# A change to a kernel

A Trainium2 kernel in raw Bass. Each change is traced through the code before it is run; then its result is given, and at the end why.

## The inputs

From the reference program:

~~~python
kernel_name = 'mk_decoder_preln_d1_seqx_r4_9d57a5'
~~~

The reference program's inputs, by name, type and shape:

~~~text
x: float32 [8, 256, 1024]
ctx_4096: float32 [8, 256, 1024]
L0_attn_Win: float32 [128, 1024]
L0_attn_bin: float32 [128]
L0_attn_ln1_w: float32 [4, 128]
L0_attn_ln1_b: float32 [4, 128]
L0_attn_phz_re: float32 [4, 128]
L0_attn_phz_im: float32 [4, 128]
L0_attn_lc_re: float32 [4, 128]
L0_attn_lc_im: float32 [4, 128]
L0_attn_sc_lin: float32 [4, 128]
L0_attn_ln2_w: float32 [4, 128]
L0_attn_ln2_b: float32 [4, 128]
L0_attn_W1: float32 [4, 512, 128]
L0_attn_b1: float32 [4, 512]
L0_attn_W2: float32 [4, 128, 512]
L0_attn_b2: float32 [4, 128]
L0_attn_lnl_w: float32 [128]
L0_attn_lnl_b: float32 [128]
L0_attn_Wout: float32 [1024, 128]
L0_attn_bout: float32 [1024]
L0_xattn_conv_w: float32 [1, 2, 7]
L0_xattn_bn_gamma: float32 [1]
L0_xattn_bn_beta: float32 [1]
L0_ffn_gate_w: float32 [1024, 8]
L0_ffn_expert_w: float32 [8, 1024, 1024]
~~~

## The kernel

This version passes the check below. Parts that the changes do not touch are left out, as marked.

~~~python
from contextlib import ExitStack
import concourse.bass as bass
from concourse import mybir
F32 = mybir.dt.float32
I32 = mybir.dt.int32
U32 = mybir.dt.uint32
BF16 = mybir.dt.bfloat16
ALU = mybir.AluOpType
ACT = mybir.ActivationFunctionType
AX = mybir.AxisListType
ds = bass.ds
P = 128
# ... lines 13 to 19 left out
def decoder_kernel(nc, x, ctx_map, w_in, b_in, ln1_w, ln1_b, phz_re, phz_im, lc_re, lc_im, sc_lin, ln2_w, ln2_b,
                   w1, b1, w2, b2, lnl_w, lnl_b, w_out, b_out, conv_w, bn_gamma, bn_beta, gate_w, expert_w, out):
    B, S, D = x.shape
# ... lines 23 to 26 left out
    N = B * S
    NT = N // P
    KD = D // P
# ... lines 30 to 51 left out
    with ctx:
# ... lines 53 to 145 left out
        ln_var = sem("ln_var")
        ln_rstd = sem("ln_rstd")
        ln_out = sem("ln_out")
        norm_at = [late[:, 2 * D - (2 - m) * 5 * NT:2 * D - (1 - m) * 5 * NT] for m in range(2)]
        JUNK = D + BANK + P // 2
        assert JUNK + S <= 2 * D - 10 * NT
        def mean_of(m, t):
            return norm_at[m][:, 2 * t:2 * t + 1]
        def mean_all(m):
            return norm_at[m][:, 0:2 * NT].rearrange("p (t a) -> p t a", a=2)[:, :, 0]
        def ve_all(m):
            return norm_at[m][:, 2 * NT:3 * NT]
        def rs_all(m):
            return norm_at[m][:, 3 * NT:4 * NT]
        def rstd_of(m, t):
            return rs_all(m)[:, t:t + 1]
        def back_of(m, t):
            return norm_at[m][:, 4 * NT + t:4 * NT + t + 1]
        def ln_stats(dve, m, t):
            v = nc.vector
            u, n = t % TPC, m * NT + t + 1
            v.bn_stats(st6[:, u, 0:6], X[:, t, 0:BANK])
            v.bn_stats(st6[:, u, 6:12], X[:, t, BANK:D]).then_inc(ln_stat, 1)
            hold(dve, ln_stat, n)
            v.bn_aggr(norm_at[m][:, 2 * t:2 * t + 2], st6[:, u, :]).then_inc(ln_mean, 1)
            dve.wait_ge(ln_mean, n)
            v.tensor_scalar(ve_all(m)[:, t:t + 1], norm_at[m][:, 2 * t + 1:2 * t + 2], EPS, None, ALU.add).then_inc(ln_var, 1)
        def ln_pow(pool, m, t):
            pool.wait_ge(ln_var, m * NT + t + 1)
            nc.gpsimd.tensor_tensor(rstd_of(m, t), ve_all(m)[:, t:t + 1], neg_half[:, 0:1], ALU.pow).then_inc(ln_rstd, 1)
        def products(pe, t):
            for n in range(2):
                to = bank[2 + 2 * (t % 2) + n][:, :]
                cols = slice(n * BANK, (n + 1) * BANK)
                if t >= 2:
                    pe.wait_ge(x1_done, 2 * (t - 2) + n + 1)
                nc.tensor.matmul(to, yn[:, t * P:(t + 1) * P], wout_t[:, cols], start=True, stop=False)
                nc.tensor.matmul(to, b_rows, b_part[:, cols], start=False, stop=False)
                pe.wait_ge(x_in[t % RQ], IN_EMBED + (t // RQ) * 16 + 16)
                nc.tensor.matmul(to, ident[:, :], X[:, t, cols], start=False, stop=True).then_inc(o2_mm, 1)
        def rows(act, t):
            for n in range(2):
                hold(act, o2_mm, 2 * t + n + 1)
                nc.scalar.copy(X[:, t, n * BANK:(n + 1) * BANK], bank[2 + 2 * (t % 2) + n][:, :]).then_inc(x1_done, 1)
        VISITS = NL * CH
        FINAL = VISITS + CH
        QUICK = 2
        WINDOW = 8 * QUICK
        LOW, HIGH = -0.5, 0.0
        AIM = KS - WINDOW / 2 + 0.5
        AIM_S = 2 * AIM - S
# ... lines 197 to 204 stand in the diff
            n = 1
            for d in shape:
                n *= d
            so += n
            assert so <= 8192
            names = "abcd"[:len(shape)]
            return Tf[:, so - n:so].rearrange(f"p ({' '.join(names)}) -> p {' '.join(names)}", **dict(zip(names, shape)))
        cT = [Xf[:, 8192 + b * KD * S:8192 + (b + 1) * KD * S].rearrange("p (k s) -> p k s", k=KD) for b in range(KEPT - 1)] + [in_sel(KD, S)]
        tabf = tab.rearrange("p k l s -> p (k l s)")
        finf = fin[:, :, :].rearrange("p a n -> p (a n)")
        ROOMS = [[Xf[:, 2 * D:3 * D], Xf[:, 3 * D:4 * D]], [tabf[:, 0:D], tabf[:, D:2 * D]], [win_t.rearrange("p k m -> p (k m)"), finf]]
        def cin(b, h):
            return ROOMS[0 if b < 2 else 1 + b % 2][h]
        RING = KD
        Mw = M[:, :, :].rearrange("p k n -> p (k n)").bitcast(F32)
        x_t = [Xf[:, e * D:(e + 1) * D].rearrange("p (k n) -> p k n", k=KD) for e in range(2)]
        wo_raw, wo_t = Xf[:, 4 * D:5 * D], Xf[:, 5 * D:6 * D]
        tab_pool, tab_dve, win_cent = sem("tab_pool"), sem("tab_dve"), sem("win_cent")
        emb_tp, emb_tpev, emb_mm, emb_ev = (sem(n) for n in ("emb_tp", "emb_tpev", "emb_mm", "emb_ev"))
        e_stat, e_mean, e_ve, e_rt, e_bc, e_bcs, e_h = (sem(n) for n in ("e_stat", "e_mean", "e_ve", "e_rt", "e_bc", "e_bcs", "e_h"))
        wo_tp, wo_ev, wo_set, bo_mm = (sem(n) for n in ("wo_tp", "wo_ev", "wo_set", "bo_mm"))
        TABLE_STEPS = 1 + 11 * (NT // 2)
        assert S == 1 << (NT // 2)
        def x_row(t):
            return Mw[:, (t % RING) * D:(t % RING + 1) * D]
        w = in_sel(2, HT, S)
        w1s = [in_sel(FF) for _ in range(2)]
        w2c = [in_sel(FT, P) for _ in range(2)]
        cs = [in_sel(P) for _ in range(2)]
        b1f = [in_sel(FT) for _ in range(2)]
        st_c, mv_c = in_sel(KD, 6), in_sel(KD, 2)
        dev, t_lo, t_hi, width, t_1, t_2, s_lo, s_hi, s_1, s_2, rise, inv, miss, side, rank, thr = (
            [in_sel(KD) for _ in range(2)] for _ in range(16))
        c_low, c_width, c_one, c_aim, c_inv = (in_sel(KD) for _ in range(5))
        top16 = [in_sel(KD, WINDOW) for _ in range(2)]
        chosen = in_sel(KD, WINDOW)
        m_cnt, off = in_sel(B * KD), in_sel(B * KD)
        off_any, off_one = in_sel(1), in_sel(1)
        off_i = sb("off_i", [P, 1], I32)
        ctx_in = [[sem(f"ctx_in{u}{h}") for h in range(CT)] for u in range(2)]
        ctx_tp, ctx_set, c_stat, c_mean, sel_pool = (sem(n) for n in ("ctx_tp", "ctx_set", "c_stat", "c_mean", "sel_pool"))
        t0_set, s0_sum, t1_set, s1_sum, t2_set, s2_sum, w_set = (sem(n) for n in (
            "t0_set", "s0_sum", "t1_set", "s1_sum", "t2_set", "s2_sum", "w_set"))
        round_max, round_rep, picked, masked_out, off_set, off_mm = (sem(n) for n in (
            "round_max", "round_rep", "picked", "masked_out", "off_set", "off_mm"))
        hid = Xf[:, 0:2 * FT * CW].rearrange("p (q t n) -> p q t n", q=2, t=FT)
        a_buf = Xf[:, 4096:6144]
        b_buf = Xf[:, 6144:8192]
        yn, sq = natf[:, 0:N], natf[:, N:2 * N]
        BC1, BC2, ZB, OB, HD, SMALL, TURN = 0, 1, 2, 3, (4, 5), 6, 7
        w1_in, w2_in = sem("w1_in"), sem("w2_in")
# ... lines 256 to 275 left out
        def batch_at(s, after):
            b, h = divmod(s - FIRST - after, 2)
            return (b, h) if 0 <= b < B else (None, h)
        def starts(s, after):
            b, h = batch_at(s, after)
            return b if h == 0 else None
        def prepared(s):
            p, step = divmod(s + 3, CH)
            return [(0, 0), (0, 1), (0, 2)] if s == -2 else [(p, step)] if 0 < p < NL and step < 3 else []
        with nc.Block() as block:
# ... lines 286 to 346 left out
            def _(pool):
# ... lines 348 to 388 left out
                def first_thresholds(b):
                    e = b % 2
                    pool.wait_ge(c_mean, b * KD + KD)
                    chain(dev[e], mv_c[:, :, 1], pos_half[:, 0:KD], ALU.pow)
                    chain(t_lo[e], dev[e], c_low, ALU.mult)
                    chain(t_lo[e], t_lo[e], mv_c[:, :, 0], ALU.subtract)
                    chain(width[e], dev[e], c_width, ALU.mult)
                    chain(t_hi[e], t_lo[e], width[e], ALU.add)
                    chained(t0_set)
                def third_threshold(b):
                    e = b % 2
                    pool.wait_ge(s0_sum, b * (2 * KD) + 2 * KD)
                    chain(rise[e], s_hi[e], s_lo[e], ALU.subtract)
                    chain(inv[e], rise[e], rise[e], ALU.mult)
                    chain(inv[e], inv[e], c_one, ALU.add)
                    chain(inv[e], inv[e], c_inv, ALU.pow)
                    chain(inv[e], inv[e], rise[e], ALU.mult)
                    chain(miss[e], c_aim, s_lo[e], ALU.subtract)
                    chain(miss[e], miss[e], width[e], ALU.mult)
                    chain(miss[e], miss[e], inv[e], ALU.mult)
                    chain(t_1[e], t_lo[e], miss[e], ALU.add)
                    chained(t1_set)
                def other_end(b):
                    e = b % 2
                    pool.wait_ge(s1_sum, b * KD + KD)
                    hold(pool, sel_pool, n_chain[0])
                    g.tensor_scalar(side[e], s_1[e], AIM_S, None, ALU.is_le).then_inc(sel_pool, 1)
                    n_chain[0] += 1
                    chain(rise[e], rise[e], side[e], ALU.mult)
                    chain(rise[e], rise[e], s_lo[e], ALU.add)
                    chain(rise[e], rise[e], s_1[e], ALU.subtract)
                    chain(width[e], width[e], side[e], ALU.mult)
                    chain(width[e], width[e], t_lo[e], ALU.add)
                    chain(width[e], width[e], t_1[e], ALU.subtract)
                def last_threshold(b):
                    e = b % 2
                    chain(inv[e], rise[e], rise[e], ALU.mult)
                    chain(inv[e], inv[e], c_one, ALU.add)
                    chain(inv[e], inv[e], c_inv, ALU.pow)
                    chain(rise[e], rise[e], inv[e], ALU.mult)
                    chain(rise[e], rise[e], width[e], ALU.mult)
                    chain(miss[e], c_aim, s_1[e], ALU.subtract)
                    chain(miss[e], miss[e], rise[e], ALU.mult)
                    chain(t_2[e], t_1[e], miss[e], ALU.add)
                    chained(t2_set)
                g.memset(ident[:, :], 0.0).then_inc(const_ready, 1)
                g.memset(ones[:, :], 1.0).then_inc(const_ready, 1)
                g.memset(ewide[:, :], 0.0).then_inc(const_ready, 1)
                g.memset(inv_col[:, :], 1.0 / P).then_inc(const_ready, 1)
                g.memset(neg_half[:, :], -0.5).then_inc(const_ready, 1)
                g.memset(pos_half[:, :], 0.5).then_inc(const_ready, 1)
                g.memset(upto_neg[:, :], 0.0).then_inc(const_ready, 1)
                pool.wait_ge(const_ready, 7)
                g.affine_select(out=ident[:, :], in_=ident[:, :], compare_op=ALU.not_equal, fill=1.0, base=0,
                                pattern=[[-1, P]], channel_multiplier=1).then_inc(const_ready, 1)
                g.affine_select(out=upto_neg[:, :], in_=upto_neg[:, :], compare_op=ALU.is_gt, fill=-1.0, base=0,
                                pattern=[[1, P]], channel_multiplier=-1).then_inc(const_ready, 1)
                g.affine_select(out=ewide[:, :], in_=ewide[:, :], compare_op=ALU.not_equal, fill=1.0, base=-(P + HALF),
                                pattern=[[1, 3 * P + TAPS - 1]], channel_multiplier=-1).then_inc(const_ready, 1)
                g.iota(io_lane, [[1, P]], base=0, channel_multiplier=0).then_inc(const_ready, 1)
                g.iota(io_slot, [[1, SLOTS]], base=0, channel_multiplier=0).then_inc(const_ready, 1)
                g.iota(io_rev, [[0, NT], [-1, E]], base=E, channel_multiplier=0).then_inc(const_ready, 1)
                g.iota(io_step, [[0, E], [P, NT]], base=0, channel_multiplier=0).then_inc(const_ready, 1)
                g.iota(io_tok, [[P, NT]], base=1, channel_multiplier=1).then_inc(const_ready, 1)
                g.iota(io_spare, [[0, 1]], base=N + 1, channel_multiplier=1).then_inc(const_ready, 1)
                g.iota(io_part, [[0, 1]], base=0, channel_multiplier=1).then_inc(const_ready, 1)
                g.memset(cos_t[:, :, 0:1], 1.0)
                g.memset(sin_t[:, :, 0:1], 0.0).then_inc(tab_pool, 1)
                pool.wait_ge(set_dve, 17)
                g.tensor_tensor(tmp[:, 8, :], tmp[:, 6, :], pos_half[:, 0:NL], ALU.pow).then_inc(set_pool, 1)
                g.tensor_tensor(tmp[:, 9, :], tmp[:, 6, :], neg_half[:, 0:NL], ALU.pow).then_inc(set_pool, 1)
                for dst, val in ((c_low, LOW), (c_width, HIGH - LOW), (c_one, 1.0), (c_aim, AIM_S), (c_inv, -1.0)):
                    ins = g.memset(dst, val)
                ins.then_inc(sel_pool, 1)
                pool.wait_ge(set_dve, 20)
                for s in range(FIRST, SLOTS_END):
                    if 0 <= s + 4 < CH:
                        power_x(s + 4)
                    if s < -1:
                        for m in range(*((0, 4), (4, 7), (7, 8))[s + 4]):
# ... lines 469 to 489 stand in the diff
                def turn_free():
                    for done, n in in_turn[0]:
                        pe.wait_ge(done, n)
                def variance(v, first, done):
                    for i in range(TPC):
                        mm = nc.tensor.matmul(var_at(v, first)[:, i:i + 1], chunk(sq, v)[:, i * P:(i + 1) * P], inv_col[:, :], start=True, stop=True)
                    mm.then_inc(done, 1)
                def spread(v, to, done):
                    for i in range(TPC):
                        mm = nc.tensor.matmul(bank[to][:, i * P:(i + 1) * P], rs[:, v % CH, i:i + 1].to_broadcast([P, P]), ident[:, :], start=True, stop=True)
                    mm.then_inc(done, 1)
                def var_first(v):
                    pe.wait_ge(sq1, v + 1)
                    if v >= 1:
                        pe.wait_ge(ve1, v)
                    if 3 <= v < VISITS + 3:
                        pe.wait_ge(ve2, v - 2)
                    if v >= 1:
                        pe.wait_ge(b1_set, min(max(v - 2, 0) // CH, NL - 1) + 1)
                    variance(v, True, var1)
                def spread_first(v):
                    pe.wait_ge(rt1, v + 1)
                    if v >= 1:
                        pe.wait_ge(yn1, v)
                    else:
                        pe.wait_ge(wo_set, 4)
                    spread(v, BC1, bc1)
                def var_second(v):
                    pe.wait_ge(sq2, v + 1)
                    pe.wait_ge(ve1, v + 3)
                    variance(v, False, var2)
                def spread_second(v):
                    pe.wait_ge(rt2, v + 1)
                    if v >= 1:
                        pe.wait_ge(yn2, v)
                    spread(v, BC2, bc2)
                def z(v):
                    pe.wait_ge(cs_set, v // CH + 1)
                    pe.wait_ge(a_back, v + 1)
                    pe.wait_ge(b_back, v + 1)
                    if v >= 1:
                        pe.wait_ge(h_mid, v)
                    nc.tensor.matmul(bank[ZB][:, :], cs[v // CH % 2], chunk(a_buf, v), start=True, stop=False)
                    nc.tensor.matmul(bank[ZB][:, :], cs[v // CH % 2], chunk(b_buf, v), start=False, stop=True).then_inc(z_mm, 1)
                def hidden(v):
                    pe.wait_ge(w1_s, v // CH + 1)
                    pe.wait_ge(yn2, v + 1)
                    for t in range(FT):
                        if v * FT + t >= 2:
                            pe.wait_ge(hid_act, v * FT + t - 1)
# ... lines 540 to 597 left out
                def embedded(t):
                    q, u = divmod(t, TPC)
# ... lines 600 to 627 left out
                for s in range(FIRST, SLOTS_END):
                    b0, h0 = batch_at(s, 0)
# ... lines 630 to 655 left out
                    if b0 is not None:
# ... lines 657 to 661 left out
                    if b0 is not None:
# ... lines 663 to 676 left out
            def _(act):
# ... lines 678 to 696 left out
                def count(b, at, sums, done, first, last):
                    for i in range(first, last):
                        out_ = unread[:, i, :] if b == 0 and done is not s2_sum else signs(b, i)
                        a.activation(out_, tile_y(b, i), ACT.Sign, bias=at[b % 2][:, i:i + 1], accum_out=sums[b % 2][:, i:i + 1]).then_inc(done, 1)
                def count_low(b, first, last):
                    hold(act, t0_set, b + 1)
                    count(b, t_lo, s_lo, s0_sum, first, last)
                def count_high(b, first, last):
                    hold(act, s0_sum, b * (2 * KD) + KD + first)
                    count(b, t_hi, s_hi, s0_sum, first, last)
                def count_third(b, first, last):
                    hold(act, t1_set, b + 1)
                    hold(act, s0_sum, b * (2 * KD) + 2 * KD)
                    count(b, t_1, s_1, s1_sum, first, last)
                def count_last(b, first, last):
                    hold(act, t2_set, b + 1)
                    hold(act, s1_sum, b * KD + KD)
                    if b >= 2:
                        hold(act, picked, 4 * (b - 1))
                    count(b, t_2, s_2, s2_sum, first, last)
                def prepare(p, step):
                    if step == 0:
                        act.wait_ge(w1_s, p + 1)
                        if p > 0:
                            hold(act, b1_mm, p)
                        a.copy(w1u, bank[TURN][:, :]).then_inc(w1_u, 1)
                    if step == 1:
                        if p >= 2:
                            hold(act, o_mm, (p - 1) * CH)
                        act.wait_ge(w2_tp, p + 1)
                        a.copy(w2c[p % 2].rearrange("p t m -> p (t m)"), bank[TURN][:, :]).then_inc(w2_set, 1)
                def x_copies(q):
                    for t in range(q * TPC, (q + 1) * TPC):
                        for h in range(2):
                            if t >= 2:
                                act.wait_ge(emb_mm, t - 1)
                            act.wait_ge(emb_tp, 2 * t + h + 1)
                            a.copy(x_t[t % 2][:, 4 * h:4 * h + 4, :], bank[HD[h]][:, :].rearrange("p (k n) -> p k n", k=4)).then_inc(emb_tpev, 1)
                    act.wait_ge(e_bc, q + 1)
                    a.copy(chunk(sq, q), bank[ZB][:, :]).then_inc(e_bcs, 1)
                act.wait_ge(set_pe, 3)
                for n in range(2):
                    a.copy(win_t[:, 4 * n:4 * n + 4, :].rearrange("p k m -> p (k m)"), bank[2 + n][:, :]).then_inc(set_act, 1)
                act.wait_ge(set_dve, 18)
                a.activation(layer_par[:, :, RHO], tmp[:, 10, :], ACT.Tanh).then_inc(set_act, 1)
                for s in range(FIRST, SLOTS_END):
                    b0, h0 = batch_at(s, 0)
                    if 0 <= s + 4 < CH:
                        x_copies(s + 4)
                    if s == -4:
                        act.wait_ge(wo_tp, 1)
                        for n in range(2):
                            a.copy(wo_t[:, n * BANK:(n + 1) * BANK], bank[n][:, :]).then_inc(wo_ev, 1)
                    if s < 0:
                        if 0 <= s + 2:
                            silu(s + 2)
                        copies(b0, 2 * h0)
                        act.wait_ge(emb_ev, s + 5)
                        square(s + 4, sq1)
                        copies(b0, 2 * h0 + 1)
                        for p, step in prepared(s):
                            prepare(p, step)
                        if starts(s, 3) is not None:
                            count_low(starts(s, 3), 0, KD)
                        continue
                    if s == 0:
                        act.wait_ge(h_mid, s + 1)
                        square(s, sq2)
                        count_high(0, 0, KD)
                        silu(s + 2)
# ... lines 767 to 792 stand in the diff
                        act.wait_ge(h_out, s)
                        square(s - 1, sq1)
                    if b0 is not None:
# ... lines 796 to 801 stand in the diff
            def _(dve):
                v_ = nc.vector
                def turn_in(v):
                    hold(dve, act1, v + 1)
                    v_.tensor_tensor(by_seq(a_buf, v), by_seq(yn, v), cos_t[:, v // CH:v // CH + 1, :].to_broadcast([P, BPC, S]), ALU.mult).then_inc(a_turn, 1)
                def scan(v):
                    if v == 0:
                        dve.wait_ge(set_act, 3)
                    dve.wait_ge(a_turn, v + 1)
                    dve.wait_ge(b_turn, v + 1)
                    rho = par(v, RHO).to_broadcast([P, S])
                    for b in range(BPC):
                        for buf, first in ((a_buf, UR0), (b_buf, UI0)):
                            part = by_seq(buf, v)[:, b, :]
                            sc = v_.tensor_tensor_scan(part, rho, part, par(v, first), ALU.mult, ALU.add)
                    sc.then_inc(scanned, 1)
                def turn_out(v):
                    hold(dve, scanned, v + 1)
                    v_.tensor_tensor(by_seq(a_buf, v), by_seq(a_buf, v), cos_t[:, v // CH:v // CH + 1, :].to_broadcast([P, BPC, S]), ALU.mult).then_inc(a_back, 1)
                def middle(v):
                    dve.wait_ge(z_mm, v + 1)
                    v_.tensor_tensor(chunk(H, v), chunk(H, v), bank[ZB][:, :], ALU.add).then_inc(h_mid, 1)
                def last(v):
                    dve.wait_ge(o_mm, v + 1)
                    v_.scalar_tensor_tensor(chunk(H, v), bank[OB][:, :], par(v, B2), chunk(H, v), ALU.add, ALU.add).then_inc(h_out, 1)
                def plus_eps(v, first, var_done, done):
                    dve.wait_ge(var_done, v + 1)
                    v_.tensor_scalar(ve[:, v % CH, :], var_at(v, first), EPS, None, ALU.add).then_inc(done, 1)
                def scale(v, src, bc_done, done):
                    dve.wait_ge(bc_done, v + 1)
                    v_.tensor_tensor(chunk(yn, v), chunk(H, v), bank[src][:, :], ALU.mult).then_inc(done, 1)
                def stats(b, h):
                    if b > 0 and h == 0:
                        hold(dve, c_mean, b * KD)
                    hold(dve, ctx_set, 4 * b + 2 * h + 2)
                    for i in range(h * HT, (h + 1) * HT):
                        v_.bn_stats(st_c[:, i, :], tile_y(b, i)).then_inc(c_stat, 1)
                def means(b):
                    if b > 0:
                        hold(dve, t0_set, b)
                    hold(dve, c_stat, b * KD + KD)
                    for i in range(KD):
                        v_.bn_aggr(mv_c[:, i, :], st_c[:, i, :]).then_inc(c_mean, 1)
                def without_under(b, h):
                    hold(dve, s2_sum, b * KD + (h + 1) * HT)
                    if b > 0:
                        hold(dve, round_max, (2 * b + h - 1) * 2 * HT)
                    ks = slice(h * HT, (h + 1) * HT)
                    v_.scalar_tensor_tensor(w[:, h, :, :], signs(b, ks), -FLT_MAX, tile_y(b, ks), ALU.mult, ALU.min).then_inc(w_set, 1)
                def greatest(b, h, r):
                    if r == 0:
                        hold(dve, w_set, 2 * b + h + 1)
                        if b >= 2:
                            hold(dve, picked, (b - 1) * 4)
                    else:
                        hold(dve, round_rep, (2 * b + h + 1) * HT)
                    for i in range(HT):
                        v_.max(top16[b % 2][:, h * HT + i, r * 8:(r + 1) * 8], w[:, h, i, :]).then_inc(round_max, 1)
                def taken(b, h):
                    hold(dve, round_max, (2 * b + h) * 2 * HT + HT)
                    for i in range(HT):
                        v_.match_replace(w[:, h, i, :], top16[b % 2][:, h * HT + i, 0:8], w[:, h, i, :], -FLT_MAX).then_inc(round_rep, 1)
                def pick(b):
                    e = b % 2
                    n = 4 * b
                    if b >= 1:
                        hold(dve, masked_out, (b - 1) * KD)
                    v_.tensor_scalar(rank[e], s_2[e], -0.5, float(KS - S // 2), ALU.mult, ALU.add).then_inc(picked, 1)
                    hold(dve, picked, n + 1)
                    v_.tensor_tensor(chosen, iota_lane[:, 0:WINDOW].unsqueeze(1).to_broadcast([P, KD, WINDOW]),
                                     rank[e].unsqueeze(2).to_broadcast([P, KD, WINDOW]), ALU.is_equal).then_inc(picked, 1)
                    hold(dve, picked, n + 2)
                    hold(dve, round_max, (2 * b + 2) * 2 * HT)
                    v_.tensor_tensor(chosen, chosen, top16[e], ALU.mult).then_inc(picked, 1)
                    hold(dve, picked, n + 3)
                    v_.tensor_reduce(thr[e], chosen, AX.X, ALU.add).then_inc(picked, 1)
                def mask(b, h):
                    hold(dve, picked, 4 * b + 4)
                    hold(dve, w_set, 2 * b + 2)
                    for i in range(h * HT, (h + 1) * HT):
                        v_.tensor_scalar(signs(b, i), tile_y(b, i), thr[b % 2][:, i:i + 1], 0.0, ALU.is_le, ALU.add,
                                         accum_out=m_cnt[:, b * KD + i:b * KD + i + 1]).then_inc(masked_out, 1)
# ... lines 884 to 953 left out
                link(v_.tensor_copy(layer_par[:, :, B1:B1 + FT], bank[0][:, 40:56].rearrange("p (l t) -> p l t", l=NL)))
                link(v_.tensor_copy(block_par[:, 0:3], bank[0][:, 56:59]))
                link(v_.tensor_copy(ph[:, :, :], bank[0][:, 24:40].rearrange("p (k l) -> p k l", k=4)))
                dve.wait_ge(ld_win, 16)
                v_.bn_stats(st6[:, 0, 0:6], nat[:, 0, 0:BANK]).then_inc(win_cent, 1)
                v_.bn_stats(st6[:, 0, 6:12], nat[:, 0, BANK:D]).then_inc(win_cent, 1)
                dve.wait_ge(win_cent, 2)
                v_.bn_aggr(mv[:, 0, :], st6[:, 0, :]).then_inc(win_cent, 1)
                dve.wait_ge(win_cent, 3)
                v_.tensor_scalar(nat[:, 0, :], nat[:, 0, :], mv[:, 0, 0:1], None, ALU.subtract).then_inc(win_cent, 1)
                re, im, lr, li = (ph[:, k, :] for k in range(4))
                t_re, t_im, t_max, t_inv, t_a, t_b, t_q, t_z, t_sq, t_rsq, t_r, c_m, s_m, t_c, t_s = (tmp[:, k, :] for k in range(15))
                link(v_.scalar_tensor_tensor(t_re, re, -1.0, re, ALU.mult, ALU.max))
                link(v_.scalar_tensor_tensor(t_im, im, -1.0, im, ALU.mult, ALU.max))
                link(v_.tensor_tensor(t_max, t_re, t_im, ALU.max))
                link(v_.tensor_scalar(t_inv, t_max, 1e-37, None, ALU.max))
                link(v_.reciprocal(t_inv, t_inv))
                link(v_.tensor_tensor(t_a, re, t_inv, ALU.mult))
                link(v_.tensor_tensor(t_b, im, t_inv, ALU.mult))
                link(v_.tensor_scalar(t_z, t_max, 0.0, None, ALU.is_equal))
                link(v_.tensor_tensor(t_a, t_a, t_z, ALU.add))
                link(v_.tensor_tensor(t_c, t_a, t_a, ALU.mult))
                link(v_.tensor_tensor(t_s, t_b, t_b, ALU.mult))
                link(v_.tensor_tensor(t_q, t_c, t_s, ALU.add))
                dve.wait_ge(set_pool, 2)
                link(v_.tensor_tensor(t_r, t_max, t_sq, ALU.mult))
                assert n_link[0] == 18
                link(v_.tensor_tensor(c_m, t_a, t_rsq, ALU.mult))
                link(v_.tensor_tensor(s_m, t_b, t_rsq, ALU.mult))
                x_stats(0)
                link(v_.tensor_tensor(t_re, lr, t_a, ALU.mult))
                link(v_.tensor_tensor(t_im, li, t_b, ALU.mult))
                link(v_.tensor_tensor(t_re, t_re, t_im, ALU.subtract))
                link(v_.tensor_tensor(layer_par[:, :, UR0], t_re, t_rsq, ALU.mult))
                link(v_.tensor_tensor(t_re, lr, t_b, ALU.mult))
                link(v_.tensor_tensor(t_im, li, t_a, ALU.mult))
                link(v_.tensor_tensor(t_re, t_re, t_im, ALU.add))
                link(v_.scalar_tensor_tensor(layer_par[:, :, UI0], t_re, -1.0, t_rsq, ALU.mult, ALU.mult))
                dve.wait_ge(set_pe, 2)
                link(v_.tensor_copy(layer_par[:, :, B2], bank[1][:, 0:NL]))
                link(v_.tensor_copy(block_par[:, 0:1], bank[1][:, NL:NL + 1]))
                assert n_link[0] == 30
                link(v_.tensor_copy(iota_lane[:, :], io_lane))
                link(v_.tensor_copy(iota_slot[:, :], io_slot))
                link(v_.tensor_copy(rev_e[:, :, :], io_rev))
                link(v_.tensor_copy(step_t[:, :, :], io_step))
                link(v_.tensor_copy(tok1[:, :], io_tok))
                link(v_.tensor_copy(spare[:, :], io_spare))
                link(v_.tensor_scalar(io_part, io_part, 5, None, ALU.logical_shift_right))
                link(v_.tensor_copy(quarter[:, :], io_part))
# ... lines 1004 to 1021 stand in the diff
                            means(b1)
                    if 0 <= s + 1 < VISITS:
# ... lines 1024 to 1045 stand in the diff
                        dve.wait_ge(wo_ev, 2)
                        for n in range(2):
                            v_.tensor_scalar(wout_t[:, n * BANK:(n + 1) * BANK], bank[n][:, :], block_par[:, 1:2], None, ALU.mult).then_inc(wo_set, 1)
                    if s == -3:
                        dve.wait_ge(bo_mm, 1)
                        dve.wait_ge(ld_bout, 16)
                        for n in range(2):
                            v_.tensor_tensor(bout_b[:, n * BANK:(n + 1) * BANK], bank[n][:, :], bout_b[:, n * BANK:(n + 1) * BANK], ALU.add).then_inc(wo_set, 1)
                    for p, step in prepared(s):
                        prepare(p, step)
                    if 0 <= s < VISITS:
                        scale(s, BC2, bc2, yn2)
                    if s in (0, 1):
                        taps(s)
                    if s == 2:
                        split_bias()
                hold(dve, masked_out, B * KD)
                v_.tensor_scalar(off, m_cnt, -float(KC), None, ALU.add).then_inc(off_set, 1)
                hold(dve, off_set, 1)
                v_.tensor_tensor(off, off, off, ALU.mult).then_inc(off_set, 1)
                hold(dve, off_set, 2)
                v_.tensor_reduce(off_one, off, AX.X, ALU.max).then_inc(off_set, 1)
                hold(dve, off_set, 3)
                v_.tensor_scalar(off_any, off_one, 0.25, None, ALU.is_gt).then_inc(off_set, 1)
                hold(dve, off_mm, 1)
                v_.tensor_copy(off_i[:, :], bank[TURN][:, 0:1]).then_inc(off_set, 1)
        free = TPC * D
        cin_all = Xf[:, free:free + CT * D].rearrange("p (h l) -> p h l", h=CT)
        WA = S + PADS
        w_all = Xf[:, free + CT * D:free + CT * D + KD * WA].rearrange("p (i s) -> p i s", i=KD)
        assert free + CT * D + KD * WA <= 3 * free
        top_all = Xf[:, 3 * free:3 * free + KD * 8].rearrange("p (i s) -> p i s", i=KD)
        all_in, all_tp, all_w, all_max, all_rep, all_mask = (sem(n) for n in ("all_in", "all_tp", "all_w", "all_max", "all_rep", "all_mask"))
        with nc.Block() as block:
            @block.sync
            def _(sp):
                missed = sp.value_load(off_i[0:1, 0:1], min_val=0, max_val=P)
                with sp.If(missed > 0):
                    sp.sem_inc(all_tp, 1)
                    with sp.Fori(0, B) as b:
                        sp.wait_ge(all_tp, b + 1)
                        sp.dma_start(cin_all, ctx_map[ds(b, 1), :, :].rearrange("a (h p) l -> p (a h) l", p=P)).then_inc(all_in, 16)
            @block.tensor
            def _(pe):
                missed = pe.value_load(off_i[0:1, 0:1], min_val=0, max_val=P)
                with pe.If(missed > 0):
                    with pe.Fori(0, B) as b:
                        pe.wait_ge(all_in, b * 16 + 16)
                        pe.wait_ge(all_w, b * 5 + 1)
                        for k in range(KD):
                            for h in range(CT):
# ... lines 1097 to 1100 left out
            def _(dve):
                v = nc.vector
                missed = dve.value_load(off_i[0:1, 0:1], min_val=0, max_val=P)
                with dve.If(missed > 0):
# ... lines 1105 to 1107 left out
                    with dve.Fori(0, B) as b:
# ... lines 1109 to 1127 left out
        UNITS = CT * B
# ... lines 1129 to 1134 left out
        pooled = ewide[:, 0:4 * KD * B].rearrange("p (m i k b) -> p m i k b", m=2, i=2, k=KD)
        logits = sb("logits", [P, NT, E])
        totals = logits[:, :, :].rearrange("p t e -> p (t e)")[:, 0:KD * B].rearrange("p (k b) -> p k b", k=KD)
# ... lines 1138 to 1142 left out
        def unit(buf, n):
            b, h = divmod(n, CT)
            return buf[:, h * KU:(h + 1) * KU, b * S:(b + 1) * S]
        def pool_at(i, n):
            b, h = divmod(n, CT)
# ... lines 1148 to 1167 left out
        z = in_late(2, KD * B)
        zz = in_late(2, KD * B)
# ... lines 1170 to 1179 left out
        CNT = D * B
# ... lines 1181 to 1274 left out
        with nc.Block() as block:
            @block.sync
            def _(sp):
                for t in range(EARLY, NT):
                    load_row(sp, t)
                for b in range(B):
# ... lines 1281 to 1286 left out
                    if b == B // 2:
                        sp.wait_ge(back_mm, 2 * B)
# ... lines 1289 to 1292 left out
                sp.wait_ge(back_mm, 4 * B)
# ... lines 1294 to 1296 left out
            def _(pool):
# ... lines 1298 to 1303 left out
                for b in range(B):
                    if b + 2 < B:
# ... lines 1306 to 1310 left out
            def _(pe):
                def turned(t):
                    b, u = divmod(t, CT)
# ... lines 1314 to 1321 left out
                for t in range(NT + LAG + 1):
# ... lines 1323 to 1328 left out
                    if NT - LAG <= t < NT + LAG - 1:
                        c, part = divmod(t - (NT - LAG), 2)
                        first_part(pe, c, part * KU, (part + 1) * KU)
                pin = pooled[:, :, :, :, :].rearrange("p m i k b -> p m i (k b)")
                zb = bank[0][:, 0:2 * KD * B].rearrange("p (i n) -> p i n", i=2)
                edge = B
# ... lines 1335 to 1337 left out
                for c in range(2):
                    for i in range(2):
                        nc.tensor.matmul(zb[:, i, edge:], band[:, c, 2 * P:3 * P], pin[:, c, i, 0:KD * B - edge], start=False, stop=False, skip_group_check=True)
                        mm = nc.tensor.matmul(zb[:, i, 0:KD * B - edge], band[:, c, 0:P], pin[:, c, i, edge:], start=False, stop=(c == 1 and i == 1),
# ... lines 1342 to 1378 left out
                for b in range(1, B):
# ... lines 1380 to 1383 left out
                    upto = CT * b if b < B - 2 else CT * b + 1 if b < B - 1 else CT * B
# ... lines 1385 to 1406 left out
            def _(act):
# ... lines 1408 to 1413 left out
                def sums(n):
                    b, h = divmod(n, CT)
# ... lines 1416 to 1421 left out
                for t in range(NT + LAG + 2):
                    b = (t - 2) // CT
                    if t >= 2 and t % CT == 0 and b < B:
# ... lines 1425 to 1427 left out
                    if t >= 2 and t % CT == 0 and b < B:
# ... lines 1429 to 1434 left out
                def gates_of(b):
# ... lines 1436 to 1441 left out
                    for k in range(KD):
                        ins = a.activation(gsel[b % 2][:, k, :], M[:, k, b * S:(b + 1) * S], ACT.Identity,
                                           scale=z[:, 0, k * B + b:k * B + b + 1], bias=z[:, 1, k * B + b:k * B + b + 1])
# ... lines 1445 to 1455 left out
                for b in range(B):
                    if b + 2 < B:
# ... lines 1458 to 1465 left out
                for h in range(CT):
                    normed((B - 1) * CT + h)
# ... lines 1468 to 1470 left out
            def _(dve):
# ... lines 1472 to 1505 left out
                dve.wait_ge(t_set, KD * B)
# ... lines 1507 to 1519 left out
                link(v.tensor_copy(z[:, :, :], bank[0][:, 0:2 * KD * B].rearrange("p (i n) -> p i n", i=2)))
# ... lines 1521 to 1523 left out
                link(v.tensor_tensor(z[:, :, :], z[:, :, :], gmean[:, :].unsqueeze(2).to_broadcast([P, 2, KD * B]), ALU.subtract))
# ... lines 1525 to 1529 left out
                link(v.tensor_tensor(z[:, :, :], z[:, :, :], grs[:, :].unsqueeze(2).to_broadcast([P, 2, KD * B]), ALU.mult))
# ... lines 1531 to 1570 left out
                for b in range(B):
# ... lines 1572 to 1590 left out
                behind(B - 1)
# ... lines 1592 to 1667 left out
        with nc.Block() as block:
# ... lines 1669 to 1683 left out
            def _(pool):
# ... lines 1685 to 1698 left out
                for u in range(2):
                    pool.wait_ge(nrm_st[u], B * 16)
# ... lines 1701 to 1859 left out
~~~

## The check

Each version is built for the chip and then run in the instruction-level simulator with its race detector on. The run must end, and the outputs must be finite and agree with the reference within bounds. A version can fail by a data race, a semaphore race, a deadlock, NaN or inf, wrong values, a read of memory that it has not written, or a refusal by the build. The simulator fills memory that was never written with NaN and refuses most reads of bytes that still belong to an earlier tile.

## Change 1, to the kernel above

~~~diff
--- before.py
+++ after.py
@@ -197,8 +197,16 @@
         FIRST = -4
         HT = KD // 2
         KEPT = 5
-        SLOTS_END = FIRST + 2 * B + 9
+        SLOTS_END = FIRST + 2 * B + 6
         assert SLOTS_END >= FINAL - 2
+        def selecting(s):
+            if s == 2:
+                return [(0, 0), (0, 1)]
+            b, h = divmod(s - FIRST - 5, 2)
+            return [(b, h)] if 0 < b < B else []
+        def masking(s):
+            b, h = divmod(s - FIRST - 7, 2)
+            return [] if not 0 <= b < B else [(b, 0), (b, 1)] if b == B - 1 else [(b, h)]
         so = 0
         def in_sel(*shape):
             nonlocal so
@@ -469,21 +477,21 @@
                             doubled(1 << m)
                     if 0 <= s + 2 < FINAL:
                         power(s + 2, ve1, rt1)
-                    if s > 0 and starts(s, 4) is not None:
-                        third_threshold(starts(s, 4))
-                    if starts(s, 5) is not None:
-                        other_end(starts(s, 5))
-                        last_threshold(starts(s, 5))
+                    due = 0 if s == 1 else starts(s, 4) if s > 0 else None
+                    if due is not None:
+                        other_end(due)
+                        last_threshold(due)
                     if 0 <= s + 1 < VISITS:
                         turn_out(s + 1)
                     if 0 <= s < VISITS:
                         power(s, ve2, rt2)
+                    due = 0 if s == 0 else starts(s, 3) if s > 0 else None
+                    if due is not None:
+                        third_threshold(due)
+                    if starts(s, 2) is not None:
+                        first_thresholds(starts(s, 2))
                     if 0 <= s + 2 < VISITS:
                         turn_in(s + 2)
-                    if s == 0:
-                        third_threshold(0)
-                    if starts(s, 2) is not None:
-                        first_thresholds(starts(s, 2))
             @block.tensor
             def _(pe):
                 in_turn = [[]]
@@ -767,26 +775,22 @@
                         copies(b0, 2 * h0)
                         copies(b0, 2 * h0 + 1)
                         count_third(0, 0, KD)
+                        count_low(1, 0, KD)
                         continue
                     if 0 <= s - 1 < VISITS:
                         hidden(s - 1)
                     if starts(s, 3) is not None:
-                        count_low(starts(s, 3), 0, KD)
-                    if starts(s, 6) is not None:
-                        count_last(starts(s, 6), 0, KD)
+                        count_high(starts(s, 3), 0, KD)
                     if 0 <= s < VISITS:
                         act.wait_ge(h_mid, s + 1)
                         square(s, sq2)
-                    if starts(s, 3) is not None:
-                        count_high(starts(s, 3), 0, HT)
-                    if starts(s, 4) is not None:
-                        count_third(starts(s, 4), 0, HT)
+                    due = 0 if s == 1 else starts(s, 4)
+                    if due is not None:
+                        count_last(due, 0, HT)
                     if 0 <= s + 2 < VISITS:
                         silu(s + 2)
-                    if starts(s, 3) is not None:
-                        count_high(starts(s, 3), HT, KD)
-                    if starts(s, 4) is not None:
-                        count_third(starts(s, 4), HT, KD)
+                    if due is not None:
+                        count_last(due, HT, KD)
                     if b0 is not None:
                         copies(b0, 2 * h0)
                     if 0 <= s - 1 < VISITS:
@@ -796,6 +800,10 @@
                         copies(b0, 2 * h0 + 1)
                     for p, step in prepared(s):
                         prepare(p, step)
+                    if starts(s, 3) is not None:
+                        count_third(starts(s, 3), 0, KD)
+                    if starts(s, 2) is not None:
+                        count_low(starts(s, 2), 0, KD)
                 for t in range(EARLY):
                     rows(act, t)
             @block.vector
@@ -1004,18 +1012,16 @@
                 link(v_.tensor_scalar(later_t[:, :], step_t[:, :, :].rearrange("p e t -> p (e t)"), 0.0, None, ALU.is_gt))
                 for s in range(FIRST, SLOTS_END):
                     b1, h1 = batch_at(s, 1)
-                    b7, h7 = batch_at(s, 7)
-                    b9, h9 = batch_at(s, 9)
                     if 0 <= s + 2 < FINAL:
                         plus_eps(s + 2, True, var1, ve1)
                     if 0 <= s + 5 < CH:
                         x_stats(s + 5)
-                    if b9 is not None:
-                        mask(b9, h9)
+                    for b, h in masking(s):
+                        mask(b, h)
                     if 0 <= s + 1 < VISITS:
                         turn_in(s + 1)
-                    if b7 is not None:
-                        without_under(b7, h7)
+                    for b, h in selecting(s):
+                        without_under(b, h)
                     if b1 is not None:
                         stats(b1, h1)
                         if h1 == 1:
@@ -1024,22 +1030,22 @@
                         scan(s + 1)
                     if 0 <= s < VISITS:
                         middle(s)
-                    if b7 is not None:
-                        greatest(b7, h7, 0)
+                    for b, h in selecting(s):
+                        greatest(b, h, 0)
                     if 0 <= s + 2 < FINAL:
                         scale(s + 2, BC1, bc1, yn1)
                     if 0 <= s + 1 < VISITS:
                         turn_out(s + 1)
                     if 0 <= s < VISITS:
                         plus_eps(s, False, var2, ve2)
-                    if b7 is not None:
-                        taken(b7, h7)
+                    for b, h in selecting(s):
+                        taken(b, h)
                     if 0 <= s - 1 < VISITS:
                         last(s - 1)
-                    if b7 is not None:
-                        greatest(b7, h7, 1)
-                        if h7 == 1:
-                            pick(b7)
+                    for b, h in selecting(s):
+                        greatest(b, h, 1)
+                        if h == 1:
+                            pick(b)
                     if 0 <= s + 4 < CH:
                         embedded(s + 4)
                     if s == -4:
~~~

### Trace

**Step 1. The hunks in order.**
- Slot constants: `SLOTS_END` falls from `FIRST + 2*B + 9` to `+ 6`. New helpers `selecting(s)` and `masking(s)` return lists of (batch, half).
- Pool loop: `other_end`/`last_threshold` move to `starts(s, 4)` (batch 0 at s = 1). `third_threshold` moves to `starts(s, 3)` (batch 0 at s = 0) and now follows `power(s, ve2, rt2)`. `first_thresholds` now precedes `turn_in(s + 2)`. Semaphores: `s0_sum`, `s1_sum`, `t0_set`, `t1_set`, `t2_set`, `sel_pool`.
- Scalar loop: `count_low(1)` joins slot 0, then `count_low` runs at `starts(s, 2)`. `count_high` and `count_third` run at `starts(s, 3)`, `count_last` at `starts(s, 4)` (batch 0 at s = 1). Buffers: `signs`, `s_lo`, `s_hi`, `s_1`, `s_2`.
- Vector loop, first part: `mask` iterates over `masking(s)`, `without_under` over `selecting(s)`. Buffers `w`, `m_cnt`.
- Vector loop, second part: `greatest(.., 0)`, `taken`, `greatest(.., 1)` and `pick` iterate over `selecting(s)`. Buffers `top16`, `w`, `thr`; semaphores `round_max`, `round_rep`, `picked`.

**Step 2. Sizes.** `BANK:D` beside `0:BANK` gives D = 1024, so KD = 8 and HT = 4. The table slices `24:40` as (4, l) give NL = 4. `Mw` holds RING = 8 rows of D words in a bf16 `M` of KD x N, so N = 2048 and NT = 16. `S == 1 << 8` gives S = 256 and B = 8. With CH = 4, VISITS = 16 and FINAL = 20. The new `SLOTS_END` is -4 + 16 + 6 = 18, and the assertion needs at least 18. It holds with nothing to spare.

**Step 3. Slot schedule.** Batch b: `first_thresholds` and `count_low` at 2b-2 (batch 0's low at -1), `count_high`, `third_threshold` and `count_third` at 2b-1 (batch 0 at slot 0), `last_threshold` and `count_last` at 2b (batch 0 at slot 1). Selection is at 2b+1 and 2b+2, with batch 0 whole in slot 2. Masks are at 2b+3 and 2b+4; batch 7 takes both halves at s = 17, the last slot. Every (b, h) appears once and in ascending order, so `m_cnt` is complete and `masked_out` reaches 64.

**Step 4. Is the `s0_sum` count order kept?** `count_high` holds `b*(2*KD) + KD + first`. Scalar issues low0 (s = -1), high0 (0), low1 (0), high1 (1), low2 (2), high2 (3). The counts run 8, 16, 24, 32 in that order, so high1's hold at 24 means low1 is complete. That matches.

**Step 5. Do Pool and Scalar block each other at slots 0 and 1?** Pool slot 0 runs `third_threshold(0)`, needing `s0_sum` 16, which `count_high(0)` delivers before Scalar reaches `count_third(0)`. Then `first_thresholds(1)` needs `c_mean` 16, supplied by Vector's `means(1)` in slot 0 ahead of `scan(1)`. Scalar's `count_low(1)` needs `t0_set` 2, which follows. In slot 1 `other_end(0)` needs `s1_sum` 8, from the end of Scalar's slot 0, and `count_last(0)` needs `t2_set` 1, produced before Pool's `turn_out(2)`. No cycle appears here.

**Step 6. Double buffers.** `count_low(b)` overwrites `s_lo[e]`, last read by `other_end(b-2)`. It holds `t0_set` b+1, which Pool raises after `last_threshold(b-2)`. `count_last(b)` overwrites `s_2[e]`, and `hold(act, picked, 4 * (b - 1))` is the end of `pick(b-2)`, at Vector slot 2b-2 while the count is in slot 2b. For b = 2 that is `picked` 4 from slot 2.

**Step 7. Vector at slot 2, by hand.** `selecting(2)` gives `[(0, 0), (0, 1)]`, the only slot with two entries. `without_under(0,0)` waits for `s2_sum` 4 and `without_under(0,1)` for 8; `count_last(0)` in Scalar slot 1 gives both. `w_set` becomes 2. Each half writes its own `w[:, h]`.

The next loop runs `greatest(0,0,0)`, holding `w_set` 1, with four `v_.max(...).then_inc(round_max, 1)`, so `round_max` = 4. `greatest(0,1,0)` holds `w_set` 2 and adds four more, so `round_max` = 8.

**Step 8. Can both `taken` calls pass?** The hold is `hold(dve, round_max, (2 * b + h) * 2 * HT + HT)`. For (0, 0) the value is 0*8 + 4 = 4 against 8, so it passes and `round_rep` becomes 4. For (0, 1) the value is 1*8 + 4 = 12 against 8.

The formula supposes that half 0 has finished both of its rounds (8 increments) before half 1's first round takes the count to 12. With the loops split by phase, half 0's second round, `greatest(0,0,1)`, comes after all `taken` calls in the same slot, behind `last(1)`.

**Step 9. Could another increment lift `round_max` to 12?** The printed increments of `round_max` are only in `greatest`, on Vector. Slots before 2 select nothing: at s = 1, `divmod(0, 2)` gives b = 0, which `0 < b` rejects. The next four increments are in `greatest(0,0,1)`, on the queue that is waiting. The Vector queue is strict FIFO in the Trainium skill's TensorE page, so nothing behind the wait can run.

**Step 10. Is `hold` a true wait?** Its definition is left out. It is the only guard at printed cross-engine points: `hold(act, t0_set, b + 1)`, `hold(dve, s2_sum, ...)` and `hold(act, o2_mm, 2 * t + n + 1)` before a read of PSUM. It therefore waits on a semaphore value, and the same call with Vector's own semaphore waits at 12.

**Step 11. The remaining phases.** In slots from 3 on only one half is selected, so the count formulas would fit: (1, 0) would have `round_max` 16 + 4 = 20 at `taken`. `greatest(0,1,1)` wants `round_rep` 8, which needs the blocked `taken(0,1)`. Mask and pick at slot 3 and after are never reached. `M` as the place of `signs(1)` at slot 0 rests on unprinted lines; `x_copies(3)` has already waited for `emb_tp` 32, which orders the x row transposes before it.

**Step 12. Weighing.** Threshold timing, buffer reuse and the end slot trace clean. The fault is at slot 2: Vector waits for `round_max` ≥ 12 with 8 reached, while the missing increments stand behind the wait. It holds on every schedule, since the values do not depend on timing. The other engines then starve on `h_out` and the later Vector results. The forecast is a deadlock.

Verdict before the run: it deadlocks (chance of passing: 3 in 100).

### Result

The version deadlocked.

~~~text
DeadlockException: Deadlock detected!
simulate(): machine quiescent with 29 timeline(s) still parked — deadlock:
  core 0 I-126: parked on SemWait { wait: SyncWait { sync_type: semaphore, id: 174, ant_name: Some("w2_tp"), wait_mode: sem_ge_imm, wait_value: Some(2), wait_reg: None }, receive_overhead_ns: 0 }
  core 0 I-1743: parked on SemWait { wait: SyncWait { sync_type: semaphore, id: 151, ant_name: Some("ctx_set"), wait_mode: sem_ge_imm, wait_value: Some(14), wait_reg: None }, receive_overhead_ns: 29 }
  core 0 I-3151: parked on SemWait { wait: SyncWait { sync_type: semaphore, id: 201, ant_name: Some("h_out"), wait_mode: sem_ge_imm, wait_value: Some(2), wait_reg: None }, receive_overhead_ns: 8 }
[cut]
~~~

## Trying a fix

Step 8 names it: `taken(0, 1)` awaits `round_max` 12 at 8. The message's `h_out` 2 is `last(1)`'s increment, behind that hold. Batch 0 needs first-round counts; `without_under(1, 0)` has the same slip: 8 no longer covers `greatest(0, 0, 1)`. The cut hides `round_max`.

~~~diff
--- before.py
+++ after.py
@@ -854,5 +854,5 @@
                     hold(dve, s2_sum, b * KD + (h + 1) * HT)
                     if b > 0:
-                        hold(dve, round_max, (2 * b + h - 1) * 2 * HT)
+                        hold(dve, round_max, max(2 * b + h - 1, 2) * 2 * HT)
                     ks = slice(h * HT, (h + 1) * HT)
                     v_.scalar_tensor_tensor(w[:, h, :, :], signs(b, ks), -FLT_MAX, tile_y(b, ks), ALU.mult, ALU.min).then_inc(w_set, 1)
@@ -867,5 +867,5 @@
                         v_.max(top16[b % 2][:, h * HT + i, r * 8:(r + 1) * 8], w[:, h, i, :]).then_inc(round_max, 1)
                 def taken(b, h):
-                    hold(dve, round_max, (2 * b + h) * 2 * HT + HT)
+                    hold(dve, round_max, (h + 1) * HT if b == 0 else (2 * b + h) * 2 * HT + HT)
                     for i in range(HT):
                         v_.match_replace(w[:, h, i, :], top16[b % 2][:, h * HT + i, 0:8], w[:, h, i, :], -FLT_MAX).then_inc(round_rep, 1)
~~~

In slot 2 `taken` now holds 4 and 8, both reached; the second rounds bring `round_max` to 16 for `pick(0)`. `without_under(1, 0)` holds that same 16, so no new block arises, and later counts are unchanged. The remaining risk is a fault hidden behind slot 2: the earlier writes to `signs(0)` and `signs(1)`, whose place is not printed, or left-out code that relied on the old slots. Passing is likely. Chance of passing: 82 in 100.

The patched version passed the check.

The pass confirms that `taken` was the block: batch 0 now holds 4 and 8, each already reached in slot 2. This cures the fault and keeps the split phases and the new schedule. The `without_under` hunk was not tested alone and adds no order, since `pick(0)` already holds `round_max` 16 before slot 3. The signs placement stays unprinted, and the patched version was not run on a chip.

## Why change 1 failed

A cumulative wait is met only if enough increments can happen without the wait having passed; increments later on the waiter's own queue cannot, while those of another engine may come after the wait has begun. That is arithmetic in the code. The kernel before the change took one half per slot through `b7, h7`, so each half finished both rounds before the next began.

A chip would be harmed too (not run): the Trainium skill's TensorE page gives VectorE a strict FIFO queue, so nothing passes the unmet wait.

The trace in hindsight. The forecast of a deadlock was right, by the real cause. Steps 7 to 9 decided it, and they hold.

Step 10 inferred that `hold` is a true wait from its use, since its definition is left out; the deadlock supports that. Step 11 said too widely that the count formulas would fit from slot 3 on: that is true of `taken`, but the target 8 of `without_under(1, 0)` no longer counts the second round `greatest(0, 0, 1)`, and the hold of `pick(0)` at 16 covers it. Step 11 also left the placement of `signs(1)` to unprinted lines. The patched version passes with the threshold, count and mask schedule unchanged, which agrees with steps 3 to 6 in the simulator. Step 12's starvation on `h_out` fits the printed wait.

To carry over. When a change puts two work units in one slot of a phase-split loop, recompute each cumulative semaphore target in the new issue order. A target that assumes the first unit has finished all its phases deadlocks if it cannot be reached without those increments and they come later on the waiting queue.
